# A change to a kernel

A Trainium2 kernel in raw Bass. Each change is traced through the code before it is run; then its result is given, and at the end why.

## The inputs

From the reference program:

~~~python
kernel_name = 'mk_xattn_ffn_d1_seqx_r8_0ee34e'
~~~

The reference program's inputs, by name, type and shape:

~~~text
x: float32 [16, 256, 128]
ctx_1024: float32 [16, 64, 128]
mask_1x1xSxS2_if1: int32 [1, 1, 256, 64]
L0_xattn_Wq: float32 [128, 128]
L0_xattn_Wk: float32 [128, 128]
L0_xattn_Wv: float32 [128, 128]
L0_xattn_Wo: float32 [128, 128]
L0_ffn_centroids: float32 [8, 128]
L0_ffn_routing_bias: float32 [8]
L0_ffn_Wfc_r: float32 [8, 512, 128]
L0_ffn_Wproj_r: float32 [8, 128, 512]
L0_ffn_Wfc_sh: float32 [2, 512, 128]
L0_ffn_Wproj_sh: float32 [2, 128, 512]
~~~

## The kernel

This version passes the check below. Parts that the changes do not touch are left out, as marked.

~~~python
import numpy as np
from contextlib import ExitStack
import concourse.bass as bass
from concourse import mybir
F32 = mybir.dt.float32
F16 = mybir.dt.float16
I32 = mybir.dt.int32
BF16 = mybir.dt.bfloat16
ALU = mybir.AluOpType
ACT = mybir.ActivationFunctionType
AX_X = mybir.AxisListType.X
P = 128
D = 128
B, S, SK = 16, 256, 64
H, DK = 16, 8
HH = H // 2
PAIRS = B // 2
TILES = B * S // P
TP = TILES // PAIRS
UNITS = 2 * PAIRS
EXPERTS, SHARED = 8, 2
NE = EXPERTS + SHARED
F = 4 * D
FC = F // P
EPS = 1e-5
W_SCALE = 64.0
REGION = B * S + 2 * P
GT = 2 * P
MAX_TILES = 2 * B * S // GT + EXPERTS
ROW = 2 * D + 2
NG = 8
LATE = PAIRS // 2
PORTIONS = ((0, TILES - 2 * TP), (TILES - 2 * TP, TILES))
PROJ_PARTS = ((0, 4), (4, 9), (9, NE))
LN2_STEPS = 3
BASICS, BUILT = 10, 26
QUARTER = 4
HALF_Q = PAIRS * HH * S // 2
SKIP = 1 << 20
NBANK = 8
BANK = 512
def xattn_moe_kernel(nc, x, ctx_t, wq_t, wk_t, wv_t, wo_t, cent_t, rbias, wfc_t, wproj_t, out, gathered, results):
    with ExitStack() as stack:
        def sb(name, shape, dt=F32):
            return stack.enter_context(nc.sbuf_tensor(name, shape, dt))
        def sem(name):
            return stack.enter_context(nc.semaphore(name))
        X = sb("X", [P, PAIRS, 2, 2, D])
# ... lines 49 to 59 left out
        V = sb("V", [P, PAIRS, D])
        kRep = sb("kRep", [P, HH, PAIRS, SK], F16)
        kPad = sb("kPad", [P, 2, H, 2, SK], F16)
        vPad = [sb(f"vPad{j}", [P, 2, HH * (P + DK)]) for j in range(2)]
        qRep = sb("qRep", [P, PAIRS, HH, S], F16)
        xn = sb("xn", [P, 2, TP, D])
        mv = sb("mv", [P, TILES, 2])
        sd = sb("sd", [P, TILES])
        rstd = sb("rstd", [P, TILES])
        shift = sb("shift", [P, TILES])
        stats = sb("stats", [P, 2 * TP, 6])
        mv2 = sb("mv2", [P, 2 * TP, 2])
# ... lines 72 to 77 left out
        consts = sb("consts", [P, 3, 2 * TP])
        xs = sb("xs", [P, TILES, ROW], F16)
        Mx = sb("Mx", [P, 2, P], BF16)
        Z = sb("Z", [P, 2, P])
        rZ = sb("rZ", [P, 2, P])
        E = sb("E", [P, 4, H, P])
        oT = sb("oT", [P, 2, 2, P])
        x2 = sb("x2", [P, 2, TILES * P], F16)
        wfcH = sb("wfcH", [P, NE, F], F16)
        wfcL = sb("wfcL", [P, NE, F], F16)
        wprojH = sb("wprojH", [P, NE, FC * D], F16)
        wprojL = sb("wprojL", [P, NE, FC * D], F16)
        gate = sb("gate", [P, 2, TILES])
        ident16 = sb("ident16", [P, P], F16)
        before = sb("before", [P, P], BF16)
        ones16 = sb("ones16", [P, P], BF16)
        member = sb("member", [P, EXPERTS, TILES], BF16)
        newrow = sb("newrow", [P, EXPERTS, TILES])
        region = sb("region", [P, EXPERTS, TILES])
        tile_no = sb("tile_no", [P, MAX_TILES, EXPERTS])
        slot = sb("slot", [P, 2, TILES], I32)
        token = sb("token", [P, 2, TILES], I32)
        counts = sb("counts", [P, EXPERTS], I32)
        tiles_of = sb("tiles_of", [P, EXPERTS], I32)
        table = sb("table", [P, 2, MAX_TILES], I32)
        padding = kPad[:].rearrange("p j h b s -> p (j h b s)")[:, 0:2 * ROW].rearrange("p (s r) -> p s r", s=2)
        x2_flat = x2[:].rearrange("p l t -> p (l t)")
        x2_rest = x2_flat[:, B * S:].bitcast(F32)
        ctxT = x2_rest[:, 0:B * SK].rearrange("p (a b s) -> p a b s", a=PAIRS, b=2)
        xnT = x2_rest[:, B * SK:B * SK + 2 * TP * P].rearrange("p (j t) -> p j t", j=2)
        q_flat = qRep[:].rearrange("p a g q -> p (a g q)")
        xg = q_flat[:, 0:NG * 2 * ROW].rearrange("p (k s r) -> p k s r", k=NG, s=2)
        xgT = q_flat[:, NG * 2 * ROW:NG * 2 * ROW + 4 * GT].rearrange("p (k l q) -> p k l q", k=2, l=2)
        yk = q_flat[:, HALF_Q:2 * HALF_Q].bitcast(F32).rearrange("p (j k t d) -> p j k t d", j=4, k=2, t=TP)
        yg = vPad[0][:].rearrange("p a s -> p (a s)")[:, 0:NG * 2 * D].rearrange("p (k s d) -> p k s d", k=NG, s=2)
        wfc_f32 = E[:, :, :, :].rearrange("p a h q -> p (a h q)")[:, 0:NE * F].rearrange(
            "p (e f) -> p e f", e=NE)
        NR = 12
        E_flat = E[:, :, :, :].rearrange("p a h q -> p (a h q)")
        rt = E_flat[:, 0:NR * TILES * EXPERTS].rearrange("p (n t e) -> p n t e", n=NR, t=TILES)
        k_flat = kRep[:].rearrange("p g a s -> p (g a s)")
        hid = k_flat[:, 0:4 * BANK].bitcast(F32).rearrange("p (j n) -> p j n", j=2)
        hidH, hidL = (E_flat[:, 4096 + 2048 * l:4096 + 2048 * l + 2048].bitcast(F16).rearrange("p (j c n) -> p j c n", j=2, c=FC)
                      for l in (0, 1))
        r1 = k_flat[:, 4 * BANK:4 * BANK + 2 * 12 * TILES].bitcast(F32).rearrange("p (n t) -> p n t", n=12)
        stats1 = E_flat[:, NE * F:NE * F + TILES * 6].rearrange("p (t s) -> p t s", s=6)
        select = xs[:].rearrange("p t r -> p (t r)")[:, 0:2 * 2 * QUARTER * P].rearrange(
            "p (w l g m) -> p w l g m", w=2, l=2, g=QUARTER)
        wq, wk, wv = (xs[:].rearrange("p t r -> p (t r)")[:, 2048 + 2 * D * i:2048 + 2 * D * i + 2 * D].bitcast(F32)
                      for i in range(3))
        ks = E_flat[:, 5376:6400].bitcast(F16).rearrange("p (l h n) -> p l h n", l=2, h=2)
        qs = E_flat[:, 6400:7424].bitcast(F16).rearrange("p (j l n) -> p j l n", j=2, l=2)
        gH, gL = (x.rearrange("p j c n -> p j (c n)")[:, :, 0:FC * GT].rearrange("p j (c n) -> p j c n", c=FC)
                  for x in (hidH, hidL))
        proj_f32 = [x2_flat[:, 0:4 * 2 * F].bitcast(F32).rearrange("p (e n) -> p e n", e=4),
                    xs[:].rearrange("p t r -> p (t r)")[:, 2816:2816 + 5 * 2 * F].bitcast(F32).rearrange(
                        "p (e n) -> p e n", e=5),
                    E_flat[:, 7424:7424 + F].rearrange("p (e n) -> p e n", e=1)]
        iota8 = sb("iota8", [P, EXPERTS])
        banks = stack.enter_context(nc.psum_tensor("banks", [P, NBANK, BANK], F32))
        k_ps = [banks[:, i, :] for i in (0, 1)]
        v_ps = [banks[:, i, :] for i in (2, 3)]
        t_ps = [banks[:, i, :] for i in (4, 5)]
        q_ps = [banks[:, i, :] for i in (6, 7)]
        spread_ps = [banks[:, 2 * i:2 * i + 2, :] for i in (0, 1)]
        scores = banks[:, 0:4, :]
        o_ps = banks[:, 4, :]
        y_ps = banks[:, 5, :]
        t2_ps = banks[:, 6:8, :]
        r_ps = banks[:, 6, :]
        rank_ps, tot_ps = (banks[:, 6, i * 256:i * 256 + 256].rearrange("p (e t) -> p e t", e=EXPERTS)
                           for i in (0, 1))
        up_ps = [banks[:, i, :] for i in (0, 1, 2, 3)]
        dn_ps = [banks[:, i, :] for i in (4, 5)]
        g_ps = [banks[:, i, 0:BANK // 2].bitcast(F16).rearrange("p (l q) -> p l q", l=2) for i in (6, 7)]
        ctx_loaded, wq_loaded, wo_loaded = sem("ctx_loaded"), sem("wq_loaded"), sem("wo_loaded")
        x_loaded = [sem(f"x_loaded{q}") for q in range(4)]
# ... lines 155 to 182 left out
        late_ready, late_added = sem("late_ready"), sem("late_added")
        h32_ready, hlo_ready, gh32_ready, ghlo_ready = (
            sem(n) for n in ("h32_ready", "hlo_ready", "gh32_ready", "ghlo_ready"))
# ... lines 186 to 199 left out
        def _(sp):
# ... lines 201 to 227 left out
            for portion, (lo, hi) in enumerate(PORTIONS):
                sp.wait_ge(scattered[portion], 16 * 2 * (hi - lo))
            def load_tile(j, k, n):
                if n is not None:
                    sp.wait_ge(yg_stored[k], 32 * n)
                    sp.sem_inc(own_waits, 1)
                row = sp.value_load(table[0:1, 1, bass.ds(j, 1)], min_val=0, max_val=EXPERTS * REGION)
                sp.dma_start(xg[:, k], gathered[bass.ds(row, GT)].rearrange("(s p) r -> p s r", p=P)
                             ).then_inc(xg_loaded[k], 16)
# ... lines 237 to 255 left out
        def _(pool):
            g = nc.gpsimd
            built = [0]
            def then(ins):
                built[0] += 1
                ins.then_inc(masks, 1)
                pool.wait_ge(masks, built[0])
            then(g.memset(ident[:], 0.0))
            then(g.affine_select(out=ident[:], in_=ident[:], compare_op=ALU.not_equal, fill=1.0, base=0,
# ... lines 265 to 298 left out
            assert built[0] == BUILT, built
            pool.wait_ge(wfc_loaded, 16)
            pool.sem_inc(own_waits, 1)
            with pool.Fori(0, NE) as e:
                g.tensor_tensor(wfcH[:, e], wfc_f32[:, e], consts[:, 2, 0:1].broadcast_to([P, F]),
                                ALU.mult).then_inc(wfcH_ready, 1)
            pool.wait_ge(wproj_loaded, 48)
            pool.sem_inc(own_waits, 1)
            for part, (lo, hi) in zip(proj_f32, PROJ_PARTS):
                with pool.Fori(0, hi - lo) as e:
                    g.tensor_tensor(wprojH[:, lo + e], part[:, e], consts[:, 2, 0:1].broadcast_to([P, F]),
                                    ALU.mult).then_inc(projH_ready, 1)
            def normalise(k, u):
                pool.wait_ge(rz_ready, u + 1)
                for half in range(2):
                    heads = E[:, k, half * HH:half * HH + HH]
                    g.tensor_tensor(heads, heads, rZ[:, k % 2, :].unsqueeze(1).broadcast_to([P, HH, P]),
                                    ALU.mult).then_inc(attn_ready, 1)
            def inverse_deviation(n):
                pool.wait_ge(seed_ready, n + 1)
                y, z = rstd2[:], newton[:]
                ops = [(z, y, y, ALU.mult), (z, z, half_var[:], ALU.mult), (z, z, consts[:, 0], ALU.add),
                       (y, y, z, ALU.mult)] * 3
                ops += [(rstd2p1[:], y, consts[:, 1], ALU.add), (shift2[:], y, neg_mean[:], ALU.mult)]
                for i, (o, a, b, op) in enumerate(ops):
                    ins = g.tensor_tensor(o, a, b, op)
                    if i < len(ops) - 1:
                        ins.then_inc(newton_step, 1)
                        pool.wait_ge(newton_step, n * (len(ops) - 1) + i + 1)
                    else:
                        ins.then_inc(rstd2_ready, 1)
            def ffn_inputs(pair, j):
                tiles = bass.ds(pair * TP, TP)
                pool.wait_ge(hi_ready, pair + 1)
                g.tensor_tensor(xs[:, tiles, D:2 * D], xn[:, j], xs[:, tiles, 0:D], ALU.subtract).then_inc(lo_ready, 1)
            def four_units(n):
                normalise(0, 4 * n)
                if n > 1:
                    ffn_inputs(2 * n - 3, 1)
                normalise(1, 4 * n + 1)
                if n:
                    inverse_deviation(n - 1)
                normalise(2, 4 * n + 2)
                normalise(3, 4 * n + 3)
                if 0 < n < PAIRS // 2 - 1:
                    ffn_inputs(2 * n - 2, 0)
            for n in range(PAIRS // 2):
                four_units(n)
            def add_norm(pair, j):
                xv = X[:, pair].rearrange("p b c d -> p (b c) d")
                g.tensor_tensor(xv, xv, xn[:, j], ALU.add).then_inc(late_added, 1)
            for j in range(2):
                pool.wait_ge(hi_ready, LATE + j + 1)
                add_norm(LATE + j, j)
            pool.wait_ge(raw_ready, UNITS)
            g.memset(padding, 0.0).then_inc(padding_ready, 1)
            pool.wait_ge(padding_ready, 1)
            g.iota(padding[:, :, 2 * D:ROW].bitcast(I32), [[0, 2], [0, 1]], base=SKIP, channel_multiplier=0
                   ).then_inc(padding_ready, 1)
            for portion, (lo, hi) in enumerate(PORTIONS):
                for k in range(2):
                    if k == 0:
                        pool.wait_ge(slot_ready, portion + 1)
                    else:
                        pool.wait_ge(token2_ready, portion + 1)
                    for i in range(lo, hi):
                        g.indirect_dma_start(
                            out=gathered, out_offset=bass.IndirectOffsetOnAxis(ap=slot[:, k, i:i + 1], axis=0),
                            in_=xs[:, i, :], in_offset=None, bounds_check=EXPERTS * REGION - 1,
                            oob_is_err=False).then_inc(scattered[portion], 16)
            for j in range(2):
                pool.wait_ge(late_ready, 3 + j)
                add_norm(PAIRS - 2 + j, j)
            with pool.Fori(0, MAX_TILES // NG) as n:
                for k in range(NG):
                    pool.wait_ge(yg_ready, NG * n + k + 1)
                    pool.sem_inc(own_waits, 1)
                    for h in range(2):
                        g.indirect_dma_start(
                            out=results,
                            out_offset=bass.IndirectOffsetOnAxis(ap=xg[:, k, h, 2 * D:ROW].bitcast(I32), axis=0),
                            in_=yg[:, k, h, :], in_offset=None, bounds_check=2 * B * S - 1,
                            oob_is_err=False).then_inc(yg_stored[k], 16)
        @block.scalar
        def _(act):
            s = nc.scalar
            for half in range(2):
                act.wait_ge(k_ready, half + 1)
                s.activation(ks[:, 0, half], k_ps[half], ACT.Copy).then_inc(khi_ready, 1)
            for i in range(2):
                act.wait_ge(v_ready, i + 1)
                s.activation(V[:, 4 * i:4 * i + 4], v_ps[i], ACT.Copy).then_inc(V_ready, 1)
            act.wait_ge(masks, BASICS)
            def deviation(q, tiles):
                act.wait_ge(mv_ready, q)
                s.activation(sd[:, tiles], mv[:, tiles, 1], ACT.Sqrt, bias=eps[:]).then_inc(sd_ready, 1)
            def first_norm(n, again):
                if again:
                    act.wait_ge(t_ready, 2 * n)
                for i in range(TP):
                    at = bass.ds((2 * n + 1) * TP + i, 1)
                    last = s.activation(xn[:, 1, i], X[:, 2 * n + 1, i // 2, i % 2, :], ACT.Identity,
                                        bias=shift[:, at], scale=rstd[:, at])
                last.then_inc(xn1_ready, 1)
            def copy_xnT(n):
                for j in range(2):
                    act.wait_ge(t_ready, 2 * n + j + 1)
                    s.activation(xnT[:, j], t_ps[j], ACT.Copy).then_inc(xnT_ready, 1)
            def high_q(n, again):
                for j in range(2):
                    act.wait_ge(q_ready, 2 * n + j + 1)
                    if again:
                        act.wait_ge(spread[0], 2 * n + j + 1)
                        act.wait_ge(spread[1], 2 * n + j + 1)
                    s.activation(qs[:, j, 0], q_ps[j], ACT.Copy).then_inc(qhi_ready, 1)
            def spread_q_out(n):
                for j in range(2):
                    act.wait_ge(spread[0], 2 * n + j + 3)
                    s.activation(qRep[:, 2 * n + j].rearrange("p (h g) q -> p g h q", h=2)[:, 0:2],
                                 spread_ps[0].rearrange("p g (h q) -> p g h q", h=2), ACT.Copy
                                 ).then_inc(spread_out[0], 1)
            def pad_k(j, pair):
                for b in range(2):
                    for odd in range(2):
                        heads = kPad[:, j].rearrange("p (g o) b s -> p o b g s", o=2)[:, odd, b]
                        last = s.activation(heads, kRep[:, :, pair], ACT.Identity, bias=zero[:],
                                            scale=head_mask[:, b, odd:odd + 1])
                last.then_inc(kPad_ready, 1)
            def spread_v(j, pair):
                for b in range(2):
                    r = slice(64 * b, 64 * b + 64)
                    dst = vPad[j][r].rearrange("p a (h s) -> p a h s", s=P + DK)[:, :, :, 64 * b:64 * b + DK]
                    src = V[r, pair, :].rearrange("p (a h d) -> p a h d", a=2, d=DK)
                    last = s.activation(dst, src, ACT.Copy)
                last.then_inc(vPad_ready, 1)
# ... lines 434 to 436 left out
            def spread_k_out(half):
                act.wait_ge(spread[0], half + 1)
                s.activation(kRep[:, half * QUARTER:half * QUARTER + 2].rearrange("p g a s -> p g (a s)"),
                             spread_ps[0], ACT.Copy).then_inc(spread_out[0], 1)
# ... lines 441 to 465 left out
            def copy_o(u, k):
                act.wait_ge(o_ready, u + 1)
                s.activation(oT[:, k % 2], o_ps[:, 0:2 * P], ACT.Copy).then_inc(oT_ready, 1)
            def exps(u, k, again):
                act.wait_ge(s_ready, u + 1)
                if again:
                    act.wait_ge(o_ready, u - 3)
                for i in range(2):
                    s.activation(E[:, k, 8 * i:8 * i + 8], scores[:, 2 * i:2 * i + 2], ACT.Exp,
                                 scale=DK ** -0.5).then_inc(exp_done, 1)
            act.wait_ge(wfcL_ready, NE)
            act.wait_ge(projL_ready, NE)
            def second_norm(n, j, again):
                pair = 2 * n + j
                act.wait_ge(rstd2_ready, n + 1)
                if again:
                    act.wait_ge(lo_ready, pair - 1)
                for i in range(TP):
                    at = slice(j * TP + i, j * TP + i + 1)
                    last = s.activation(xn[:, j, i], X[:, pair, i // 2, i % 2, :], ACT.Identity,
                                        bias=shift2[:, at], scale=rstd2[:, at])
                last.then_inc(xn2_ready, 1)
                act.wait_ge(xn2_ready, pair + 1)
                s.activation(xs[:, bass.ds(pair * TP, TP), 0:D], xn[:, j], ACT.Copy).then_inc(hi_ready, 1)
            def add_norm(n, j):
                pair = 2 * n + j
                act.wait_ge(xn2_ready, pair + 1)
                for i in range(TP):
                    xv = X[:, pair, i // 2, i % 2, :]
                    at = slice(j * TP + i, j * TP + i + 1)
                    last = s.activation(xv, xv, ACT.Identity, bias=shift2[:, at], scale=rstd2p1[:, at])
                last.then_inc(x2_added, 1)
            def copy_x2(pair):
                act.wait_ge(t2_ready, pair + 1)
                s.activation(x2[:, :, bass.ds(pair * BANK, BANK)], t2_ps, ACT.Copy).then_inc(x2_ready, 1)
            def four_units(n, first=False, second=False, third=False, last=False):
                for k in range(4):
# ... lines 503 to 511 left out
                        pad_k(1, 2 * n + 3)
                    if k == 1 and not first:
                        spread_v(1, 2 * n + 1)
                    if k == 3 and not last:
                        spread_v(0, 2 * n + 2)
                    if k == 0 and not (first or second):
                        second_norm(n - 2, 1, not third)
                        add_norm(n - 2, 0)
                    if k == 1 and not (first or second):
                        add_norm(n - 2, 1)
                    if k in (1, 2) and not (first or second):
                        copy_x2(2 * n - 5 + k)
                if not first:
                    second_norm(n - 1, 0, not second)
            four_units(0, first=True)
            four_units(1, second=True)
            four_units(2, third=True)
            four_units(3, last=True)
            second_norm(PAIRS // 2 - 2, 1, True)
            def gelus(i, e, again):
                if again:
                    act.wait_ge(dn_ready, i - 1)
                for c in range(FC):
                    act.wait_ge(up_ready, i * FC + c + 1)
                    if again or e or c > 1:
                        act.wait_ge(hlo_ready, i * FC + c - 1)
                    s.activation(hid[:, c % 2], up_ps[c], ACT.Gelu, scale=1.0 / W_SCALE).then_inc(h32_ready, 1)
                    s.activation(hidH[:, e, c], up_ps[c], ACT.Gelu, scale=1.0 / W_SCALE).then_inc(h_ready, 1)
            def sigmoid_exps(portion):
                lo, hi = PORTIONS[portion]
                act.wait_ge(rneed, 2 * portion + 2)
                s.activation(rt[:, 1:3, lo:hi], rt[:, 1:3, lo:hi], ACT.Exp, scale=-1.0).then_inc(rexp, 1)
            act.wait_ge(y_ready, UNITS - 3)
            copy_o(UNITS - 2, 0)
            for pair in (LATE, LATE + 1):
                copy_x2(pair)
            sigmoid_exps(0)
            act.wait_ge(y_ready, UNITS - 2)
            copy_o(UNITS - 1, 1)
            for i in range(2):
                gelus(i, i, False)
            for i in range(2):
                copy_x2(PAIRS - 2 + i)
                gelus(2 + i, i, True)
            gelus(4, 0, True)
            sigmoid_exps(1)
            gelus(5, 1, True)
            with act.Fori(3, PAIRS) as n:
                for e in range(2):
                    gelus(2 * n + e, e, True)
            act.wait_ge(rneed, 6)
            s.activation(r1[:, 4:6], r1[:, 4:6], ACT.Exp).then_inc(rexp, 1)
            def routed_gelus(i, j, again):
                if again:
                    act.wait_ge(gdn_ready, i - 1)
                for c in range(2):
                    act.wait_ge(gup_ready, 2 * i + c + 1)
                    if again or j:
                        act.wait_ge(ghlo_ready, 2 * i + c - 1)
                    s.activation(hid[:, c], up_ps[2 * j + c], ACT.Gelu, scale=1.0 / W_SCALE).then_inc(gh32_ready, 1)
                    s.activation(gH[:, j, 2 * c:2 * c + 2], up_ps[2 * j + c].rearrange("p (c q) -> p c q", c=2),
                                 ACT.Gelu, scale=1.0 / W_SCALE).then_inc(gh_ready, 1)
            act.wait_ge(dn_ready, SHARED * PAIRS)
            act.wait_ge(hlo_ready, SHARED * PAIRS * FC)
            for j in range(2):
                routed_gelus(j, j, False)
            with act.Fori(1, MAX_TILES // 2) as n:
                for j in range(2):
                    routed_gelus(2 * n + j, j, True)
        @block.vector
        def _(dve):
            v = nc.vector
            v.memset(select, 0.0).then_inc(select_ready, 1)
            dve.wait_ge(select_ready, 1)
            dve.wait_ge(masks, BASICS)
            groups = ident[:].rearrange("p (b g x) -> p g b x", b=2, x=16)
            for which in range(2):
                for low in range(2):
                    m = select[:, which, low].rearrange("p g (b r s x) -> p g b r s x", b=2, r=2, s=2)
                    for i in range(2):
                        last = v.tensor_copy(m[:, :, :, i, low] if which == 0 else m[:, :, :, low, i], groups)
            last.then_inc(select_ready, 1)
            v.tensor_reduce(head_mask[:], stripe[:].rearrange("p o (b j) -> p b o j", b=2), AX_X, ALU.add
                            ).then_inc(mask_ready, 1)
            for half in range(2):
                dve.wait_ge(khi_ready, half + 1)
                v.tensor_tensor(ks[:, 1, half], k_ps[half], ks[:, 0, half], ALU.subtract).then_inc(klo_ready, 1)
            def first_stats(q):
                dve.wait_ge(x_loaded[q], 16)
                own = range(8 * q, 8 * q + 8)
                for i in own:
                    last = v.bn_stats(stats1[:, i, :], X[:, i // 4, i // 2 % 2, i % 2, :])
                last.then_inc(ln_step, 1)
                dve.wait_ge(ln_step, q + 1)
                for i in own:
                    last = v.bn_aggr(mv[:, i, :], stats1[:, i, :])
                last.then_inc(mv_ready, 1)
            def inverse(i, tiles):
                dve.wait_ge(sd_ready, i + 1)
                v.reciprocal(rstd[:, tiles], sd[:, tiles]).then_inc(inv_step, 1)
                dve.wait_ge(inv_step, i + 1)
                v.scalar_tensor_tensor(shift[:, tiles], mv[:, tiles, 0], -1.0, rstd[:, tiles], ALU.mult, ALU.mult
                                       ).then_inc(rstd_ready, 1)
            def first_norm(n, again):
                if again:
                    dve.wait_ge(t_ready, 2 * n - 1)
                for i in range(TP):
                    at = (2 * n) * TP + i
                    last = v.tensor_scalar(xn[:, 0, i], X[:, 2 * n, i // 2, i % 2, :], mv[:, bass.ds(at, 1), 0],
                                           rstd[:, bass.ds(at, 1)], ALU.subtract, ALU.mult)
                last.then_inc(xn_ready, 1)
            def low_q(n):
                for j in range(2):
                    dve.wait_ge(qhi_ready, 2 * n + j + 1)
                    v.tensor_tensor(qs[:, j, 1], q_ps[j], qs[:, j, 0], ALU.subtract).then_inc(qlo_ready, 1)
            def spread_q_out(n):
                for j in range(2):
                    dve.wait_ge(spread[1], 2 * n + j + 3)
                    v.tensor_copy(qRep[:, 2 * n + j].rearrange("p (h g) q -> p g h q", h=2)[:, 2:4],
                                  spread_ps[1].rearrange("p g (h q) -> p g h q", h=2)).then_inc(spread_out[1], 1)
# ... lines 632 to 634 left out
            def spread_k_out(half):
                dve.wait_ge(spread[1], half + 1)
                v.tensor_copy(kRep[:, half * QUARTER + 2:half * QUARTER + 4].rearrange("p g a s -> p g (a s)"),
                              spread_ps[1]).then_inc(spread_out[1], 1)
            def low_w(e):
                dve.wait_ge(wfcH_ready, e + 1)
                v.scalar_tensor_tensor(wfcL[:, e], wfc_f32[:, e], W_SCALE, wfcH[:, e],
                                       ALU.mult, ALU.subtract).then_inc(wfcL_ready, 1)
            def low_proj(part, e):
                lo = PROJ_PARTS[part][0]
                dve.wait_ge(projH_ready, lo + e + 1)
                v.scalar_tensor_tensor(wprojL[:, lo + e], proj_f32[part][:, e], W_SCALE, wprojH[:, lo + e],
                                       ALU.mult, ALU.subtract).then_inc(projL_ready, 1)
            first_stats(1)
            spread_k_out(0)
# ... lines 650 to 672 left out
            low_proj(2, 0)
            def second_stats(n, again):
                dve.wait_ge(x_added, 4 * n + 4)
                for i in range(2 * TP):
# ... lines 677 to 693 left out
            def max_heads(u, k):
                dve.wait_ge(raw_ready, u + 1)
                v.tensor_reduce(Mx[:, k % 2, :], scores.rearrange("p b (h q) -> p q (b h)", q=P),
                                AX_X, ALU.max).then_inc(max_ready, 1)
            def sum_heads(u, k):
                dve.wait_ge(exp_done, 2 * u + 2)
                v.tensor_reduce(Z[:, k % 2, :], E[:, k].rearrange("p h q -> p q h"), AX_X,
                                ALU.add).then_inc(z_ready, 1)
                dve.wait_ge(z_ready, u + 1)
                v.reciprocal(rZ[:, k % 2, :], Z[:, k % 2, :]).then_inc(rz_ready, 1)
            def add_attention(u, qh, pair):
                dve.wait_ge(y_ready, u + 1)
                v.tensor_tensor(X[:, pair, :, qh, :], X[:, pair, :, qh, :],
                                y_ps[:, 0:2 * D].rearrange("p (b d) -> p b d", b=2), ALU.add).then_inc(x_added, 1)
            def four_units(n, first, second):
                for k in range(4):
                    u = 4 * n + k
                    max_heads(u, k)
                    if not (first and k == 0):
                        if not (first and k < 3):
                            dve.wait_ge(attn_ready, 2 * u - 4)
                        sum_heads(u - 1, (k - 1) % 4)
                    if not (first and k < 3):
                        add_attention(u - 3, (k + 1) % 2, 2 * n + (k - 3) // 2)
                    if k == 2 and not first:
                        second_stats(n - 1, not second)
# ... lines 720 to 727 left out
            dve.wait_ge(rstep, 1)
            v.tensor_tensor(centL[:], cent[:], centH[:], ALU.subtract).then_inc(rstep, 1)
            def late_low(pair, j):
                tiles = slice(pair * TP, pair * TP + TP)
                v.tensor_tensor(xs[:, tiles, D:2 * D], xn[:, j], xs[:, tiles, 0:D], ALU.subtract
                                ).then_inc(late_ready, 1)
            add_attention(UNITS - 3, 1, PAIRS - 2)
            for j in range(2):
                dve.wait_ge(hi_ready, LATE + j + 1)
                late_low(LATE + j, j)
            add_attention(UNITS - 2, 0, PAIRS - 1)
            def add_shared(pair, j):
                if pair < LATE:
                    dve.wait_ge(x2_added, pair + 1)
                else:
                    dve.wait_ge(late_added, pair - LATE + 1)
                dve.wait_ge(dn_ready, SHARED * pair + SHARED)
                xv = X[:, pair].rearrange("p b c d -> p (b c d)")
                v.scalar_tensor_tensor(xv, dn_ps[j], 1.0 / W_SCALE, xv, ALU.mult, ALU.add).then_inc(acc_done, 1)
            def low_hidden(i, c):
                dve.wait_ge(h_ready, i * FC + c + 1)
                dve.wait_ge(h32_ready, i * FC + c + 1)
                if i > 1:
                    dve.wait_ge(dn_ready, i - 1)
                v.tensor_tensor(hidL[:, i % 2, c], hid[:, c % 2], hidH[:, i % 2, c], ALU.subtract
                                ).then_inc(hlo_ready, 1)
            steps = [2]
            def then(ins):
                steps[0] += 1
                ins.then_inc(rstep, 1)
                dve.wait_ge(rstep, steps[0])
            cum, tot = (rt[:, i].rearrange("p t e -> p (t e)").rearrange("p (e t) -> p e t", e=EXPERTS)
                        for i in (10, 11))
            def scores_in(portion):
                lo, hi = PORTIONS[portion]
                t, tok8 = slice(lo, hi), [P, hi - lo, EXPERTS]
                dve.wait_ge(route_ready, portion + 1)
                then(v.tensor_copy(rt[:, 0, t], r_ps[:, 0:(hi - lo) * EXPERTS].rearrange("p (t e) -> p t e", e=EXPERTS)))
                v.tensor_copy(rt[:, 1, t], rt[:, 0, t]).then_inc(rneed, 1)
                v.tensor_tensor(rt[:, 2, t], rt[:, 0, t], bias8[:].unsqueeze(1).broadcast_to(tok8), ALU.add
                                ).then_inc(rneed, 1)
            def choose(portion, i=None):
                def low(c):
                    if i is not None:
                        low_hidden(i, c)
                lo, hi = PORTIONS[portion]
                t, tok8 = slice(lo, hi), [P, hi - lo, EXPERTS]
                def all8(x):
                    return x.unsqueeze(2).broadcast_to(tok8)
                def pick(scores_, slot, k):
                    then(v.tensor_reduce(r1[:, k, t], scores_, AX_X, ALU.max))
                    then(v.tensor_tensor(rt[:, slot, t], scores_, all8(r1[:, k, t]), ALU.is_equal))
                    then(v.tensor_tensor(rt[:, slot, t], rt[:, slot, t], iota8[:].unsqueeze(1).broadcast_to(tok8),
                                         ALU.mult))
                    then(v.tensor_reduce(r1[:, k + 1, t], rt[:, slot, t], AX_X, ALU.max))
                    then(v.tensor_tensor(rt[:, slot + 1, t], rt[:, slot, t], all8(r1[:, k + 1, t]), ALU.is_equal))
                dve.wait_ge(rexp, portion + 1)
                then(v.tensor_scalar(rt[:, 1:3, t], rt[:, 1:3, t], 1.0, None, ALU.add))
                then(v.reciprocal(rt[:, 3:5, t], rt[:, 1:3, t]))
# ... lines 787 to 794 left out
                low(3)
            def place(portion, i):
                lo, hi = PORTIONS[portion]
                t = slice(lo, hi)
                dve.wait_ge(rank_ready, portion + 1)
                then(v.tensor_copy(tot[:, :, t], tot_ps[:, :, 0:hi - lo]))
                then(v.tensor_tensor_scan(rt[:, 10].rearrange("p t e -> p (t e)"),
                                          newrow[:].rearrange("p e t -> p (e t)"),
                                          rt[:, 11].rearrange("p t e -> p (t e)"), 0.0, ALU.mult, ALU.add))
                if hi == TILES:
                    then(v.tensor_copy(counts[:], cum[:, :, TILES - 1]))
                c = cum[:, :, t]
                then(v.tensor_tensor(c, c, tot[:, :, t], ALU.subtract))
                then(v.tensor_tensor(c, c, rank_ps[:, :, 0:hi - lo], ALU.add))
                then(v.tensor_tensor(c, c, region[:, :, t], ALU.add))
                low_hidden(i, 0)
                for k, hot in enumerate((6, 9)):
# ... lines 812 to 814 left out
                    low_hidden(i, k + 1)
                v.tensor_copy(xs[:, t, 2 * D:ROW].bitcast(I32), token[:, 0, t].unsqueeze(2)).then_inc(slot_ready, 1)
                low_hidden(i, 3)
            def low_expert(i):
                for c in range(FC):
                    low_hidden(i, c)
                    if c == 1 and i % 2 == 0:
                        add_shared(i // 2 - 1, (i // 2 - 1) % 2)
            def second_rows(portion):
                lo, hi = PORTIONS[portion]
                dve.wait_ge(scattered[portion], 16 * (hi - lo))
                v.tensor_copy(xs[:, lo:hi, 2 * D:ROW].bitcast(I32), token[:, 1, lo:hi].unsqueeze(2)
                              ).then_inc(token2_ready, 1)
# ... lines 828 to 853 left out
            for j in range(2):
                pair = PAIRS - 2 + j
                for i in range(TP):
                    at = j * TP + i
                    last = v.tensor_scalar(xn[:, j, i], X[:, pair, i // 2, i % 2, :], mv2[:, at, 0:1],
                                           y[:, at:at + 1], ALU.subtract, ALU.mult)
                then(last)
                then(v.tensor_copy(xs[:, pair * TP:pair * TP + TP, 0:D], xn[:, j]))
# ... lines 862 to 871 left out
            dve.wait_ge(slot_ready, 2)
            then(v.tensor_copy(r1[:, 9, 0:EXPERTS], counts[:]))
            nt, end = r1[:, 10, 0:EXPERTS], r1[:, 11, 0:EXPERTS]
            then(v.tensor_scalar(tiles_of[:], r1[:, 9, 0:EXPERTS], float(GT - 1), None, ALU.add))
            then(v.tensor_scalar(tiles_of[:], tiles_of[:], GT.bit_length() - 1, None, ALU.logical_shift_right))
            low_hidden(8, 0)
# ... lines 878 to 885 left out
                "p (j e) -> p j e", e=EXPERTS)
            spent = rt[:, 8:10].rearrange("p a t e -> p (a t e)")[:, 0:MAX_TILES * EXPERTS].rearrange(
                "p (j e) -> p j e", e=EXPERTS)
            tj = rt[:, 7].rearrange("p t e -> p (t e)")
            ej, sj, rj = (tj[:, i * MAX_TILES:(i + 1) * MAX_TILES] for i in range(3))
            for n, hot in enumerate((6, 9)):
                then(v.tensor_tensor(rt[:, 5], rt[:, hot], rt[:, 3], ALU.mult))
                then(v.tensor_reduce(r1[:, 4 + n], rt[:, 5], AX_X, ALU.add))
            low_hidden(8, 2)
            then(v.tensor_tensor(passed, tile_no[:], end.unsqueeze(1).broadcast_to(wide), ALU.is_ge))
            then(v.tensor_tensor(spent, passed, nt.unsqueeze(1).broadcast_to(wide), ALU.mult))
            then(v.tensor_reduce(ej, passed, AX_X, ALU.add))
            then(v.tensor_reduce(sj, spent, AX_X, ALU.add))
            low_hidden(8, 3)
            then(v.tensor_tensor(rj, tile_no[:, :, 0], sj, ALU.subtract))
            then(v.tensor_scalar(rj, rj, float(GT), None, ALU.mult))
            then(v.scalar_tensor_tensor(rj, ej, float(REGION), rj, ALU.mult, ALU.add))
            then(v.tensor_scalar(table[:, 1], rj, float(EXPERTS * REGION), None, ALU.min))
            v.tensor_scalar(table[:, 0], ej, float(EXPERTS - 1), None, ALU.min).then_inc(table_ready, 1)
            then(v.tensor_tensor(r1[:, 6], r1[:, 4], r1[:, 5], ALU.max))
            v.tensor_tensor(r1[:, 4], r1[:, 4], r1[:, 6], ALU.subtract).then_inc(rneed, 1)
            v.tensor_tensor(r1[:, 5], r1[:, 5], r1[:, 6], ALU.subtract).then_inc(rneed, 1)
            for i in range(9, SHARED * PAIRS):
                low_expert(i)
                if i == 13:
                    second_rows(1)
            add_shared(PAIRS - 1, 1)
            dve.wait_ge(rexp, 3)
            then(v.tensor_tensor(r1[:, 7], r1[:, 4], r1[:, 5], ALU.add))
            then(v.reciprocal(r1[:, 8], r1[:, 7]))
            for n in range(2):
                then(v.tensor_tensor(gate[:, n], r1[:, 4 + n], r1[:, 8], ALU.mult))
            def routed_copies(i, k, again):
                dve.wait_ge(gT_ready, i + 1)
                if again:
                    dve.wait_ge(gup_ready, 2 * i - 2)
                v.tensor_copy(xgT[:, k % 2], g_ps[k % 2]).then_inc(xgT_ready, 1)
            def results_out(i, k):
                dve.wait_ge(gdn_ready, i + 1)
                v.tensor_scalar(yg[:, k].rearrange("p s d -> p (s d)"), dn_ps[k % 2][:, 0:2 * D], 1.0 / W_SCALE, None,
                                ALU.mult).then_inc(yg_ready, 1)
            def routed_lows(i, j):
                for c in range(2):
                    dve.wait_ge(gh_ready, 2 * i + c + 1)
                    dve.wait_ge(gh32_ready, 2 * i + c + 1)
                    v.tensor_tensor(gL[:, j, 2 * c:2 * c + 2], hid[:, c].rearrange("p (c q) -> p c q", c=2),
                                    gH[:, j, 2 * c:2 * c + 2], ALU.subtract).then_inc(ghlo_ready, 1)
            routed_copies(0, 0, False)
            routed_copies(1, 1, False)
            for k in range(NG):
                routed_lows(k, k % 2)
                routed_copies(k + 2, k % 2, True)
                if k:
                    results_out(k - 1, k - 1)
            with dve.Fori(1, MAX_TILES // NG - 1) as n:
                for k in range(NG):
                    routed_lows(NG * n + k, k % 2)
                    routed_copies(NG * n + k + 2, k % 2, True)
                    results_out(NG * n + k - 1, (k - 1) % NG)
            m = MAX_TILES // NG - 1
            for k in range(NG):
                routed_lows(NG * m + k, k % 2)
                if k < NG - 2:
                    routed_copies(NG * m + k + 2, k % 2, True)
                results_out(NG * m + k - 1, (k - 1) % NG)
            results_out(MAX_TILES - 1, NG - 1)
            for a in range(PAIRS):
                dve.wait_ge(yk_loaded[a % 4], 32 * (a // 4 + 1))
                for c in range(2):
                    for i in range(TP):
# ... lines 956 to 962 left out
        def _(pe):
# ... lines 964 to 976 left out
            pe.wait_ge(wq_loaded, 16)
            def transposes(n, again):
                for j in range(2):
                    pe.wait_ge((xn_ready, xn1_ready)[j], n + 1)
                    if again:
                        pe.wait_ge(xnT_ready, 2 * n + j - 1)
                    for i in range(TP):
                        last = t.transpose(t_ps[j][:, P * i:P * i + P], xn[:, j, i, :], ident[:])
                    last.then_inc(t_ready, 1)
            def project_q(n, again):
                for j in range(2):
                    pe.wait_ge(xnT_ready, 2 * n + j + 1)
                    if again:
                        pe.wait_ge(qlo_ready, 2 * n + j - 1)
                    for half in range(2):
                        for b in range(2):
                            last = t.matmul(q_ps[j][64 * b:64 * b + 64, S * half:S * half + S],
                                            wq[:, 64 * half:64 * half + 64], xnT[:, j, S * b:S * b + S],
                                            start=True, stop=True)
                    last.then_inc(q_ready, 1)
            def spread_parts(i, which, high, low, reused):
                for side in range(2):
                    if reused:
                        pe.wait_ge(spread_out[side], i)
                    for g in range(2):
                        sel = 2 * side + g
                        t.matmul(spread_ps[side][:, g, :], select[:, which, 0, sel], high, start=True, stop=False)
                        last = t.matmul(spread_ps[side][:, g, :], select[:, which, 1, sel], low, start=False,
                                        stop=True)
                    last.then_inc(spread[side], 1)
            def spread_q(n):
                for j in range(2):
                    pe.wait_ge(qlo_ready, 2 * n + j + 1)
                    spread_parts(2 * n + j + 2, 1, qs[:, j, 0], qs[:, j, 1], True)
# ... lines 1011 to 1023 left out
            def raw_scores(u, k, pair, first):
                for i in range(4):
                    if not first and i % 2 == 0:
                        pe.wait_ge(exp_done, 2 * u + i // 2 - 1)
                    for h in range(4 * i, 4 * i + 4):
                        last = t.matmul(scores[:, i, P * (h % 4):P * (h % 4) + P],
                                        kPad[:, k // 2, h].rearrange("p b s -> p (b s)"),
                                        qRep[:, pair, h // 2, P * (k % 2):P * (k % 2) + P],
                                        start=(h % 4 == 0), stop=False, skip_group_check=True)
                last.then_inc(raw_ready, 1)
            def minus_max(u, k):
                pe.wait_ge(max_ready, u + 1)
                for i in range(4):
                    last = t.matmul(scores[:, i, :], negI[:], Mx[:, k % 2, :].unsqueeze(1).broadcast_to([P, 4, P]),
                                    start=False, stop=True, skip_group_check=True)
                last.then_inc(s_ready, 1)
            def weighted_values(u, k, half):
                pe.wait_ge(attn_ready, 2 * u + half + 1)
                for h in range(HH):
                    last = t.matmul(o_ps[:, P * half:P * half + P], vPad[k // 2][:, half, h * P:(h + 1) * P],
                                    E[:, k, half * HH + h, :], start=(h == 0), stop=(h == HH - 1))
                if half:
                    last.then_inc(o_ready, 1)
            def project_out(u, k, first):
                pe.wait_ge(oT_ready, u + 1)
                if not first:
                    pe.wait_ge(x_added, u)
                for b in range(2):
                    for half in range(2):
                        last = t.matmul(y_ps[:, D * b:D * b + D], oT[:, k % 2, half], wo[:, b, half],
                                        start=(half == 0), stop=(half == 1))
                last.then_inc(y_ready, 1)
# ... lines 1056 to 1058 left out
            def four_units(n, first=False, inputs=False):
                for k in range(4):
# ... lines 1061 to 1076 left out
                    if k in (1, 2) and inputs:
                        ffn_transposes(2 * n - 5 + k, True)
            def ffn_transposes(pair, again):
                if pair < LATE:
                    pe.wait_ge(lo_ready, pair + 1)
                else:
                    pe.wait_ge(late_ready, pair - LATE + 1)
                if again:
                    pe.wait_ge(x2_ready, pair)
                for l in range(2):
                    for i in range(TP):
                        last = t.matmul(t2_ps[:, l, P * i:P * i + P], xs[:, pair * TP + i, D * l:D * l + D],
                                        ident16[:], start=True, stop=True)
                last.then_inc(t2_ready, 1)
# ... lines 1091 to 1099 left out
            pe.wait_ge(wfcL_ready, NE)
            def route(portion):
                lo, hi = PORTIONS[portion]
                pe.wait_ge(x2_ready, hi // TP)
                for i in range(lo, hi):
                    tok = slice(P * i, P * i + P)
                    o = r_ps[:, EXPERTS * (i - lo):EXPERTS * (i - lo) + EXPERTS]
                    t.matmul(o, x2[:, 0, tok], centL[:], start=True, stop=False)
                    t.matmul(o, x2[:, 1, tok], centH[:], start=False, stop=False)
                    last = t.matmul(o, x2[:, 0, tok], centH[:], start=False, stop=True)
                last.then_inc(route_ready, 1)
            def ranks(portion):
                lo, hi = PORTIONS[portion]
                pe.wait_ge(member_ready, portion + 1)
                t.matmul(rank_ps[:, :, 0:hi - lo], before[:], member[:, :, lo:hi], start=True, stop=True)
                t.matmul(tot_ps[:, :, 0:hi - lo], ones16[:], member[:, :, lo:hi], start=True, stop=True
                         ).then_inc(rank_ready, 1)
            def shared_up(pair, e, i, c):
                if type(i) is not int or i:
                    pe.wait_ge(h_ready, i * FC + c - 3)
                f = slice(c * P, c * P + P)
                tok = bass.ds(pair * BANK, BANK)
                t.matmul(up_ps[c], wfcH[:, e, f], x2[:, 1, tok], start=True, stop=False)
                t.matmul(up_ps[c], wfcL[:, e, f], x2[:, 0, tok], start=False, stop=False)
                t.matmul(up_ps[c], wfcH[:, e, f], x2[:, 0, tok], start=False, stop=True).then_inc(up_ready, 1)
            def shared_expert(pair, j, e, i, dn_reused=True, last=False):
                for c in range(FC):
                    if c == 0:
                        shared_up(pair, e, i, FC - 1)
                    elif not last:
                        shared_up(pair + e, 1 - e, i + 1, c - 1)
                    pe.wait_ge(hlo_ready, i * FC + c + 1)
                    if c == 0 and e == 0 and dn_reused:
                        pe.wait_ge(acc_done, pair - 1)
# ... lines 1134 to 1176 left out
            def gather_transpose(i, k, n, first_two=False):
                pe.wait_ge(xg_loaded[k], 16 * n + 16)
                if not first_two:
                    pe.wait_ge(xgT_ready, i - 1)
                for l in range(2):
                    for h in range(2):
                        last = t.transpose(g_ps[k % 2][:, l, P * h:P * h + P], xg[:, k, h, D * l:D * l + D], ident16[:])
                last.then_inc(gT_ready, 1)
            def experts_of(i, count):
                _, values = nc.values_load_multi_w_load_instructions(
                    table[0:1, 0, bass.ds(i, count)], engines=[mybir.EngineType.PE], min_val=0, max_val=EXPERTS - 1)
                return [value + SHARED for value in values]
# ... lines 1189 to 1201 left out
            def routed_down(i, k, e, first):
                j = k % 2
                pe.wait_ge(ghlo_ready, 2 * i + 2)
                if not first:
                    pe.wait_ge(yg_ready, i - 1)
                for h in range(2):
                    for c in range(FC):
                        o, tok, f = dn_ps[j][:, P * h:P * h + P], slice(P * h, P * h + P), bass.ds(c * D, D)
                        t.matmul(o, gH[:, j, c, tok], wprojL[:, e, f], start=(c == 0), stop=False)
                        t.matmul(o, gH[:, j, c, tok], wprojH[:, e, f], start=False, stop=False)
                        last = t.matmul(o, gL[:, j, c, tok], wprojH[:, e, f], start=False, stop=(c == FC - 1))
                last.then_inc(gdn_ready, 1)
            pe.wait_ge(table_ready, 1)
            pe.wait_ge(acc_done, PAIRS)
            pe.wait_ge(h_ready, SHARED * PAIRS * FC)
            gather_transpose(0, 0, 0, True)
            expert = experts_of(0, NG)
# ... lines 1219 to 1237 left out
def kernel(**inputs):
# ... lines 1239 to 1256 left out
    aps = [nc.dram_tensor(k, a.shape, mybir.dt.from_np(a.dtype), kind="ExternalInput").ap()
           for k, a in arrays.items()]
    out = nc.dram_tensor("out", (B * S, D), F32, kind="ExternalOutput").ap()
    gathered = nc.dram_tensor("gathered", (EXPERTS * REGION + GT, ROW), F16, kind="Internal").ap()
    results = nc.dram_tensor("results", (2 * B * S, D), F32, kind="Internal").ap()
# ... lines 1262 to 1265 left out
~~~

## The check

Each version is built for the chip and then run in the instruction-level simulator with its race detector on. The run must end, and the outputs must be finite and agree with the reference within bounds. A version can fail by a data race, a semaphore race, a deadlock, NaN or inf, wrong values, a read of memory that it has not written, or a refusal by the build. The simulator fills memory that was never written with NaN and refuses most reads of bytes that still belong to an earlier tile.

## Change 1, to the kernel above

~~~diff
--- before.py
+++ after.py
@@ -116,10 +116,10 @@
         E_flat = E[:, :, :, :].rearrange("p a h q -> p (a h q)")
         rt = E_flat[:, 0:NR * TILES * EXPERTS].rearrange("p (n t e) -> p n t e", n=NR, t=TILES)
         k_flat = kRep[:].rearrange("p g a s -> p (g a s)")
-        hid = k_flat[:, 0:4 * BANK].bitcast(F32).rearrange("p (j n) -> p j n", j=2)
+        hid = k_flat.bitcast(F32).rearrange("p (c n) -> p c n", c=FC)
         hidH, hidL = (E_flat[:, 4096 + 2048 * l:4096 + 2048 * l + 2048].bitcast(F16).rearrange("p (j c n) -> p j c n", j=2, c=FC)
                       for l in (0, 1))
-        r1 = k_flat[:, 4 * BANK:4 * BANK + 2 * 12 * TILES].bitcast(F32).rearrange("p (n t) -> p n t", n=12)
+        r1 = kPad[:].rearrange("p j h b s -> p (j h b s)")[:, 2 * ROW:2 * ROW + 2 * 12 * TILES].bitcast(F32).rearrange("p (n t) -> p n t", n=12)
         stats1 = E_flat[:, NE * F:NE * F + TILES * 6].rearrange("p (t s) -> p t s", s=6)
         select = xs[:].rearrange("p t r -> p (t r)")[:, 0:2 * 2 * QUARTER * P].rearrange(
             "p (w l g m) -> p w l g m", w=2, l=2, g=QUARTER)
@@ -533,9 +533,9 @@
                     act.wait_ge(dn_ready, i - 1)
                 for c in range(FC):
                     act.wait_ge(up_ready, i * FC + c + 1)
-                    if again or e or c > 1:
-                        act.wait_ge(hlo_ready, i * FC + c - 1)
-                    s.activation(hid[:, c % 2], up_ps[c], ACT.Gelu, scale=1.0 / W_SCALE).then_inc(h32_ready, 1)
+                    if again or e:
+                        act.wait_ge(hlo_ready, i * FC + c - 3)
+                    s.activation(hid[:, c], up_ps[c], ACT.Gelu, scale=1.0 / W_SCALE).then_inc(h32_ready, 1)
                     s.activation(hidH[:, e, c], up_ps[c], ACT.Gelu, scale=1.0 / W_SCALE).then_inc(h_ready, 1)
             def sigmoid_exps(portion):
                 lo, hi = PORTIONS[portion]
@@ -566,9 +566,9 @@
                     act.wait_ge(gdn_ready, i - 1)
                 for c in range(2):
                     act.wait_ge(gup_ready, 2 * i + c + 1)
-                    if again or j:
-                        act.wait_ge(ghlo_ready, 2 * i + c - 1)
-                    s.activation(hid[:, c], up_ps[2 * j + c], ACT.Gelu, scale=1.0 / W_SCALE).then_inc(gh32_ready, 1)
+                    if again:
+                        act.wait_ge(ghlo_ready, 2 * i + c - 3)
+                    s.activation(hid[:, 2 * j + c], up_ps[2 * j + c], ACT.Gelu, scale=1.0 / W_SCALE).then_inc(gh32_ready, 1)
                     s.activation(gH[:, j, 2 * c:2 * c + 2], up_ps[2 * j + c].rearrange("p (c q) -> p c q", c=2),
                                  ACT.Gelu, scale=1.0 / W_SCALE).then_inc(gh_ready, 1)
             act.wait_ge(dn_ready, SHARED * PAIRS)
@@ -749,7 +749,7 @@
                 dve.wait_ge(h32_ready, i * FC + c + 1)
                 if i > 1:
                     dve.wait_ge(dn_ready, i - 1)
-                v.tensor_tensor(hidL[:, i % 2, c], hid[:, c % 2], hidH[:, i % 2, c], ALU.subtract
+                v.tensor_tensor(hidL[:, i % 2, c], hid[:, c], hidH[:, i % 2, c], ALU.subtract
                                 ).then_inc(hlo_ready, 1)
             steps = [2]
             def then(ins):
@@ -907,7 +907,7 @@
             v.tensor_tensor(r1[:, 5], r1[:, 5], r1[:, 6], ALU.subtract).then_inc(rneed, 1)
             for i in range(9, SHARED * PAIRS):
                 low_expert(i)
-                if i == 13:
+                if i == 14:
                     second_rows(1)
             add_shared(PAIRS - 1, 1)
             dve.wait_ge(rexp, 3)
@@ -928,7 +928,7 @@
                 for c in range(2):
                     dve.wait_ge(gh_ready, 2 * i + c + 1)
                     dve.wait_ge(gh32_ready, 2 * i + c + 1)
-                    v.tensor_tensor(gL[:, j, 2 * c:2 * c + 2], hid[:, c].rearrange("p (c q) -> p c q", c=2),
+                    v.tensor_tensor(gL[:, j, 2 * c:2 * c + 2], hid[:, 2 * j + c].rearrange("p (c q) -> p c q", c=2),
                                     gH[:, j, 2 * c:2 * c + 2], ALU.subtract).then_inc(ghlo_ready, 1)
             routed_copies(0, 0, False)
             routed_copies(1, 1, False)
~~~

### Trace

1. The diff, hunk by hunk.
 - `hid` grows from two F32 slots of 512 (F16 elements 0 to 2047 of `kRep`) to four slots over all of `kRep`.
 - `r1` moves from `kRep` F16 elements 2048 to 2815 to `kPad` F16 elements from `2 * ROW`.
 - `gelus`: slot `c % 2` becomes `c`; the `hlo_ready` wait goes from `i*FC+c-1` to `i*FC+c-3`, under `again or e`.
 - `routed_gelus`: slot `c` becomes `2*j+c`; the `ghlo_ready` wait goes from `2i+c-1` to `2i+c-3`, under `again`.
 - `low_hidden`: reads slot `c`.
 - The DVE loop over `range(9, 16)`: `second_rows(1)` runs after `low_expert(14)` rather than after `low_expert(13)`.
 - `routed_lows`: reads slot `2*j+c`.

2. Shape of `hid`. `kRep` is [P, 8, 8, 64] F16, which is 4096 elements per partition, so 2048 F32 after the bitcast, and FC = 512/128 = 4 gives slots of 512. The fit is exact, with nothing past the end of `kRep`. The old `r1` bytes now lie in slots 2 and 3, and `r1` has left them under its only name.

3. Shape of `r1`. ROW = 258, so it begins at element 516, byte 1032, a multiple of 4. TILES = 4096/128 = 32, so its length is 2*12*32 = 768 F16 and it ends at 1284, under the 4096 of `kPad`. `padding` is elements 0 to 515. The Pool memset and iota of `padding`, and any transfer out of it, touch disjoint bytes.

4. Question: can DVE write `r1` while PE still reads `kPad` for scores? PE reads `kPad[:, k // 2, h]` in `raw_scores`, whose last matmul increments `raw_ready`. The printed DVE writers of `r1` are in `choose` and later, both defined after the DVE `four_units` loop. In that loop `max_heads(15, 3)` executes `dve.wait_ge(raw_ready, u + 1)` with 16 = UNITS. The ACT writes by `pad_k` precede those matmuls through `kPad_ready`. That wait orders the new place. The body of `choose` is partly left out; its printed `pick` writes each `r1` row before reading it.

5. Question: can ACT write `hid` slots 2 and 3 while `kRep` is still needed? The printed readers of `kRep` are `pad_k` activations on ACT, and the writers are the `spread_k_out` pair, early. Each pair's slice in `pad_k` spans every g, so it already covered both halves of `kRep`. Before `gelus(0, ...)`, ACT has waited on `y_ready` up to UNITS - 2 = 14. All `pad_k` calls lie in ACT's earlier `four_units` or ahead of it, and unit 13's output depends through PE on scores made from padded pair 6. For pair 7, ACT's queue is strict FIFO by the Trainium skill, and `kPad_ready` belongs to the preparation for units 14 and 15. `copy_o(UNITS - 1, 1)` waits for `o_ready` 16, which unit 15's scores must precede. That closes it.

6. `gelus` by hand. `low_hidden(i, c)` is increment `4i+c+1` of `hlo_ready`. Trip i=0: no wait, first use of four distinct slots. Trip i=1, c=0: waits 1, which is `low_hidden(0, 0)`, the previous reader of slot 0. Trip i=8, c=2: waits 31, which is `low_hidden(7, 2)`. Trip i=15, c=3: waits 60, which is `low_hidden(14, 3)`. Each is exactly the previous reader of that slot. `hidH[:, e, c]` is reused two experts later under `dn_ready >= i-1`, which the diff keeps. `up_ps` is freed by `h_ready`, unchanged.

7. `routed_gelus` by hand. Entry waits for `hlo_ready` 64, so all four slots are free. i=0 uses slots 0 and 1, i=1 uses 2 and 3, with no further wait needed. i=2, c=0 waits `ghlo_ready` 1, the read of i=0, c=0. i=3, c=1 waits 4, the read of i=1, c=1. The distance of two experts matches `j`. `routed_lows` reads slot `2*j+c`, the same one ACT wrote. Correct.

8. The moved `second_rows(1)`. It waits `scattered[1] >= 16 * 8` (the portion is tiles 24 to 32), copies `token[:, 1, 24:32]` and increments `token2_ready`, for the second time. Who needs that increment? Pool, in portion 1, k = 1: `pool.wait_ge(token2_ready, portion + 1)`, value 2. Only after those scatters does Pool reach `pool.wait_ge(late_ready, 3 + j)` and `add_norm(PAIRS - 2 + j, j)`, which increments `late_added`.

9. Question: does DVE need that `late_added` before the moved call? `low_expert(i)` contains `if c == 1 and i % 2 == 0: add_shared(i // 2 - 1, ...)`.
 - i=10: `add_shared(4, 0)` waits `late_added >= 1`. Pool's early pair of `add_norm(LATE + j, j)` gives 1 and 2, before the scatters.
 - i=12: `add_shared(5, 1)` waits 2, also from that pair.
 - i=14: `add_shared(6, 0)` waits `late_added >= 6 - 4 + 1 = 3`. The third increment is Pool's `add_norm(6, 0)`, which comes after the portion 1, k = 1 scatters in Pool's program.

10. In the earlier order, `second_rows(1)` ran after `low_expert(13)`, so `token2_ready` reached 2 before the wait for 3. In the new order DVE reaches `add_shared(6, 0)` inside `low_expert(14)` at c == 1, with `second_rows(1)` still behind it. Pool waits for `token2_ready` 2 with the third `late_added` behind that wait. DVE waits for `late_added` 3 with the second `token2_ready` behind that wait. Each engine's stream executes its waits in program order, so neither advances. The increment of `token2_ready` is printed only in `second_rows`, and that of `late_added` only in Pool's `add_norm`; ACT's function of the same name increments `x2_added`.

11. Does anything before the cycle fail? The `hlo_ready` counts needed up to i=14, c=1 come from `low_hidden` in order, and the buffers in steps 2 to 7 are covered. PE and ACT then stall too: PE needs `hlo_ready` for expert 14's remaining chunks, which DVE cannot supply.

12. Weighing. The buffer changes are consistent in slots, counts and lifetimes. The moved `second_rows(1)` closes a cycle between DVE and Pool on every schedule, independent of timing. The forecast is a deadlock at DVE's `add_shared(6, 0)` against Pool's wait for `token2_ready` 2.

Verdict before the run: it deadlocks (chance of passing: 2 in 100).

### Result

The version deadlocked.

~~~text
DeadlockException: Deadlock detected!
simulate(): machine quiescent with 40 timeline(s) still parked — deadlock:
  core 0 I-1697: parked on SemWait { wait: SyncWait { sync_type: semaphore, id: 167, ant_name: Some("up_ready"), wait_mode: sem_ge_reg, wait_value: None, wait_reg: Some("Activation_tmp_1693") }, receive_overhead_ns: 4 }
  core 0 I-203: parked on SemWait { wait: SyncWait { sync_type: semaphore, id: 183, ant_name: Some("scattered1"), wait_mode: sem_ge_imm, wait_value: Some(256), wait_reg: None }, receive_overhead_ns: 0 }
  core 0 I-2936: parked on SemWait { wait: SyncWait { sync_type: semaphore, id: 172, ant_name: Some("late_added"), wait_mode: sem_ge_imm, wait_value: Some(3), wait_reg: None }, receive_overhead_ns: 11 }
  core 0 I-5540: parked on SemWait { wait: SyncWait { sync_type: semaphore, id: 174, ant_name: Some("hlo_ready"), wait_mode: sem_ge_imm, wait_value: Some(59), wait_reg: None }, receive_overhead_ns: 29 }
  core 0 I-5554: parked on Dev
~~~

## Trying a fix

Step 10 found it: `late_added` 3 is DVE's wait in `add_shared(6, 0)`, `hlo_ready` 59 is PE's at expert 14, c=2, and `scattered1` 256 is SP's full count, which Pool cannot supply without `token2_ready` 2. The message is cut at "parked on Dev".

~~~diff
--- before.py
+++ after.py
@@ -908,5 +908,5 @@
             for i in range(9, SHARED * PAIRS):
                 low_expert(i)
-                if i == 14:
+                if i == 13:
                     second_rows(1)
             add_shared(PAIRS - 1, 1)
~~~

With `second_rows(1)` back after `low_expert(13)`, `token2_ready` reaches 2 before DVE waits for `late_added` 3, so Pool can finish its scatters and reach `add_norm(6, 0)`. The four `hid` slots and the moved `r1` stay. Their later trips and the routed half were not reached in the failing run; the counts of steps 6 and 7 hold. The remaining risk is a left-out access to `kRep` or `kPad`. Chance of passing: 92 in 100.

The patched version passed the check.

The pass confirms that the cycle is gone and that no second fault lay behind it in the simulator; the patched version was not run on a chip. The patch cures the fault and adds no wait. It gives up one part of the change, the later place of `second_rows(1)`, and keeps the four `hid` slots and the moved `r1`.

## Why change 1 failed

Each engine takes its waits in program order, so two waits hang when the increment for each stands behind the other; this rule comes from the code and the message. The printed part of the message shows DVE's wait for `late_added` 3 but not Pool's for `token2_ready` 2; that half rests on the code, on SP's wait for `scattered1` 256 and on the patch that passed. Before the change, `second_rows(1)` stood ahead of `low_expert(14)` and kept the cycle open. A chip would hang as well: the Trainium skill, "Debugging Trainium Hangs", lists an unsatisfiable set of semaphore waits among the usual causes.

The trace in hindsight. The forecast was right, by the true cause; steps 8 to 10 decided it. One sentence of step 2 is false: "The old `r1` bytes now lie in slots 2 and 3". Slot 2 is F16 elements 2048 to 3071 of `kRep`, so the old `r1`, elements 2048 to 2815, lies in slot 2 alone; the forecast does not depend on it. Step 11 foresaw PE short of expert 14's remaining chunks, which the message bears out. "for the second time" in step 8 rests on the first `second_rows` call, whose line is left out; step 4 rests on the printed part of `choose`, and "All `pad_k` calls lie in ACT's earlier `four_units` or ahead of it" in step 5 rests on left-out lines of ACT's stream: the one printed call pads pair `2 * n + 3`, so the calls for the other pairs are not shown. The patched version keeps the `hid` and `r1` changes and passed, so the buffer changes judged sound in steps 2 to 7 stand in the simulator.

To carry over. When a call that posts a semaphore is moved later in one engine's stream, list the waits it now passes and follow the increment behind each into the stream that posts it, and through any further engine that stream waits for, checking whether a wait on the moved post stands ahead of it.
